# A change to a kernel

A Trainium2 kernel in raw Bass. Each change is traced through the code before it is run; then its result is given, and at the end why.

## The inputs

From the reference program:

~~~python
kernel_name = 'mk_decoder_preln_d4_seqx_r8_9bbc5f'
~~~

The reference program's inputs, by name, type and shape:

~~~text
x: float32 [8, 128, 128]
ctx_2048: float32 [8, 120, 256]
mask_BxS2_if0: int32 [8, 120]
mask_BxS2_ik0: int32 [8, 120]
L0_attn_W_Q: float32 [128, 128]
L0_attn_W_K: float32 [128, 128]
L0_attn_W_V: float32 [128, 128]
L0_attn_W_O: float32 [128, 128]
L0_xattn_W_in: float32 [128, 128]
L0_xattn_b_in: float32 [128]
L0_xattn_g_res: float32 [128]
L0_xattn_g_init: float32 [256]
L0_ffn_gate_w: float32 [128, 8]
L0_ffn_gate_b: float32 [8]
L0_ffn_w1: float32 [8, 128, 512]
L0_ffn_b1: float32 [8, 512]
L0_ffn_w2: float32 [8, 512, 128]
L0_ffn_b2: float32 [8, 128]
L1_attn_ln1_g: float32 [128]
L1_attn_ln1_b: float32 [128]
L1_attn_ln2_g: float32 [128]
L1_attn_ln2_b: float32 [128]
L1_attn_W1: float32 [128, 512]
L1_attn_b1: float32 [512]
L1_attn_W2: float32 [512, 128]
L1_attn_b2: float32 [128]
L1_xattn_b: float32 [1]
L1_ffn_router_w: float32 [8, 128]
L1_ffn_router_b: float32 [8]
L1_ffn_lang_w: float32 [4, 128]
L1_ffn_lang_b: float32 [4]
L1_ffn_w1: float32 [8, 128, 512]
L1_ffn_b1: float32 [8, 512]
L1_ffn_w2: float32 [8, 512, 128]
L1_ffn_b2: float32 [8, 128]
L2_attn_W_in: float32 [128, 512]
L2_attn_conv_w: float32 [4, 256, 256]
L2_attn_conv_b: float32 [256]
L2_attn_W_x: float32 [256, 96]
L2_attn_W_dt: float32 [64, 256]
L2_attn_b_dt: float32 [256]
L2_attn_A_log: float32 [256, 16]
L2_attn_D: float32 [256]
L2_attn_W_out: float32 [256, 128]
L2_xattn_Wq: float32 [128, 1024]
L2_xattn_Wkv: float32 [256, 2048]
L2_xattn_null_kv: float32 [2, 64]
L2_xattn_Wout: float32 [1024, 128]
L2_xattn_ln_scale: float32 [128]
L2_xattn_ln_bias: float32 [128]
L2_ffn_shared_w1: float32 [256, 128]
L2_ffn_shared_w2: float32 [128, 256]
L2_ffn_expert_w1: float32 [8, 256, 128]
L2_ffn_expert_w2: float32 [8, 128, 256]
L2_ffn_router_w: float32 [8, 128]
L2_ffn_ln_gamma: float32 [128]
L2_ffn_ln_beta: float32 [128]
L3_attn_w_qkv: float32 [128, 384]
L3_attn_w_out: float32 [128, 128]
L3_xattn_W_in: float32 [128, 128]
L3_xattn_b_in: float32 [128]
L3_xattn_g_res: float32 [128]
L3_xattn_g_init: float32 [256]
L3_ffn_Wg: float32 [128, 8]
L3_ffn_bg: float32 [8]
L3_ffn_W1: float32 [8, 128, 512]
L3_ffn_b1: float32 [8, 512]
L3_ffn_W2: float32 [8, 512, 128]
L3_ffn_b2: float32 [8, 128]
~~~

## The kernel

This version passes the check below. Parts that the changes do not touch are left out, as marked.

~~~python
from contextlib import ExitStack
import numpy as np
import concourse.bass as bass
from concourse import mybir
F32 = mybir.dt.float32
F32R = mybir.dt.float32r
BF16 = mybir.dt.bfloat16
I32 = mybir.dt.int32
U16 = mybir.dt.uint16
ACT = mybir.ActivationFunctionType
ALU = mybir.AluOpType
AX = mybir.AxisListType
P = 128
B, S, D = 8, 128, 128
TOK = B * S
M, CTX = 120, 256
LN_EPS = 1e-5
HALF = 512
DEPOOL_EPS = 0.001
NEG = -1e30
# ... lines 21 to 23 left out
        self.sem, self.total = sem, 0
# ... lines 25 to 30 left out
        self.sem, self.base = sem, base
    def upto(self, n):
        return self.sem, n + self.base
class Chain:
    def __init__(self, eng, sem):
        self.eng, self.sem, self.base, self.n = eng, sem, 0, 0
        self.i, self.per = None, 0
    def step(self, ins):
        ins.then_inc(self.sem, 1)
        self.n += 1
    def settle(self):
        if self.i is None:
            if self.base + self.n:
                self.eng.wait_ge(self.sem, self.base + self.n)
        else:
            self.eng.wait_ge(self.sem, self.i * self.per + (self.base + self.n))
    def link(self, ins):
        self.step(ins)
        self.settle()
# ... lines 50 to 54 left out
def strided(flat, n, step, width):
    return bass.AP(tensor=flat.tensor, offset=flat.offset, ap=[flat.ap[0], [step, n], [1, width]])
def bcast(ap, axis, n):
    new = ap.unsqueeze(axis)
# ... lines 59 to 61 left out
class Norm:
    def __init__(self, k, src=None, again=False, eps=LN_EPS):
# ... lines 64 to 67 left out
    def vector(self, dve):
        k = self.k
        k.dchain.settle()
        if self.again:
            total = dve.tensor_scalar(k.var_eps[:, :], k.mv[:, :, 1], 1.0 + self.eps, self.eps ** 2, ALU.mult, ALU.add)
# ... lines 73 to 76 left out
        for b in range(B):
            dve.tensor_scalar(k.xn[:, b, :], self.src[:, b, :], k.mv[:, b, 0:1], k.rstd[:, b:b + 1],
                              ALU.subtract, ALU.mult).then_inc(self.xn_ready.sem, 1)
# ... lines 80 to 84 left out
def token_stats(k, dve, src, bs):
    for b in bs:
        k.dchain.step(dve.bn_stats(k.bn[:, b, :], src[:, b, :]))
    k.dchain.settle()
    for b in bs:
        k.dchain.step(dve.bn_aggr(k.mv[:, b, :], k.bn[:, b, :]))
# ... lines 91 to 108 left out
class Attention:
    UNITS = 4
    def __init__(self, k, norm, turn, kind, setup=None):
        self.k, self.norm, self.turn, self.kind = k, norm, turn, kind
        self.setup = setup
# ... lines 114 to 119 left out
        self.v = k.ctx.rearrange("t (b n) -> t b n", b=B)[:, :, P:CTX] if kind == "context" else k.v_tok if self.proj else k.xn
        self.q_all = k.q_all if self.proj else k.xnT
# ... lines 122 to 144 left out
    def each(self, eng, step, aside=None):
        step(0, 0)
        with eng.Fori(0, B // 2 - 1) as i:
            step(i, 1)
            step(i + 1, 0)
        if aside:
            aside(eng)
        step(B // 2 - 1, 1)
# ... lines 153 to 155 left out
    def tensor(self, pe):
# ... lines 157 to 159 left out
        if self.setup:
            self.setup.tensor_counts(pe)
            k.arrived(pe, "masks")
# ... lines 163 to 175 left out
        def aside(pe):
            pe.wait_ge(*self.p_ready.upto(4 * B))
            self.setup.tensor_second(pe)
        self.each(pe, sequence, aside if self.setup else None)
        self.out(pe, B // 2, 0)
    def project(self, pe):
# ... lines 182 to 189 left out
        if self.setup:
            self.setup.tensor_index(pe)
# ... lines 192 to 202 left out
    def scores(self, pe, i, p, u):
# ... lines 204 to 211 left out
        if self.kind == "context":
            pe.matmul(out, k.ones, bcast(k.key_row[:, bass.ts(b, M)], 1, self.per), start=True, stop=False)
# ... lines 214 to 253 left out
    def vector(self, dve):
        k, c = self.k, self.k.dchain
        if self.proj:
            self.keys(dve)
        if self.kind == "rope":
            self.setup.vector_counts(dve)
        else:
# ... lines 261 to 264 left out
            self.query_key_parts(dve, c, 0, 0)
            self.key_blocks(dve, 0, 0)
# ... lines 267 to 278 left out
        if self.setup:
            self.setup.vector_second(dve)
# ... lines 281 to 298 left out
    def keys(self, dve):
# ... lines 300 to 307 left out
        for h in range(2):
            for j in range(2):
# ... lines 310 to 312 left out
                k.dchain.step(dve.tensor_tensor(four(k.terms[h][:, q]), four(k.ps[:, 4 * h + 2 * j, :]),
                                                bcast(k.cosT, 1, 4), ALU.mult))
                dve.tensor_tensor(four(k.terms[h][:, r]), four(k.ps[:, 4 * h + 2 * j + 1, :]),
                                  bcast(k.sinT, 1, 4), ALU.mult).then_inc(self.turned_qk.sem, 1)
    def maxima(self, dve, i, p, u):
        k, c = self.k, self.k.dchain
# ... lines 319 to 322 left out
        dve.tensor_scalar(k.nmx[p][:, hs], k.mx[p][:, hs], -self.scale, None, ALU.mult)\
            .then_inc(self.max_ready.sem, 1)
    def turned_weights(self, dve, i, p, u):
        k = self.k
        b = 2 * i + p
        dve.wait_ge(*self.pt_done.upto(4 * b + u + 1))
        dve.wait_ge(*self.av_even.upto(2 * b + u // 2))
        n = self.per * P
        dve.tensor_copy(k.pT[0][0:self.T, :, :].rearrange("t h q -> t (h q)")[:, 0:n],
                        k.ps[0:self.T, PT0, 0:n]).then_inc(self.ptv_ready.sem, 1)
    def sums(self, dve, i, p, u):
        k, c = self.k, self.k.dchain
        dve.wait_ge(*self.p_ready.upto(4 * (2 * i + p) + u + 1))
        hs = slice(u * self.per, (u + 1) * self.per)
        c.link(dve.tensor_reduce(k.total[p][:, hs], k.p[p][:, hs, 0:self.T], AX.X, ALU.add))
        dve.reciprocal(k.rec[p][:, hs], k.total[p][:, hs]).then_inc(self.rec_ready.sem, 1)
    def residual(self, dve, i, p):
        k = self.k
        b = 2 * i + p
        base, dst = (k.xn, k.r) if self.kind == "self" else (k.x, k.x)
        dve.wait_ge(*self.y_done.upto(b))
        dve.tensor_tensor(dst[:, b - 1, :], base[:, b - 1, :], k.ps[:, MB, 0:P], ALU.add).then_inc(self.res_done.sem, 1)
    def pool(self, pool):
        k, c = self.k, self.k.pchain
        pool.wait_ge(*self.turn.xT_ready.upto(1))
        for p in range(2):
            c.step(pool.memset(k.v_block[p][:, 0:self.H, :], 0.0))
        if self.kind == "rope":
            pool.wait_ge(*self.turn.xT_ready.upto(2))
            for h in range(2):
                for j, dst in enumerate((k.q_all, k.k_all)):
                    pool.wait_ge(*self.turned_qk.upto(2 * h + j + 1))
# ... lines 355 to 364 stand in the diff
        self.query_key_parts(pool, c, 0, 1)
        self.key_blocks(pool, 0, 1)
        if self.proj:
            pool.wait_ge(*self.v_ready.upto(2))
        self.values_of(pool, 0, 0)
        def sequence(i, p, keys=True, values=True):
            self.normalise(pool, i, p, 0)
            if keys:
                self.query_key_parts(pool, c, i + 1, p)
            self.normalise(pool, i, p, 1)
            if keys:
                self.key_blocks(pool, i + 1, p)
            self.normalise(pool, i, p, 2)
            if values:
                self.values_of(pool, *((i, 1) if p == 0 else (i + 1, 0)))
            self.normalise(pool, i, p, 3)
        sequence(0, 0)
        with pool.Fori(0, B // 2 - 2) as i:
            c.enter(i, 2 * 2 * (1 if self.k_all is self.q_all else 2))
            sequence(i, 1)
            sequence(i + 1, 0)
        c.leave(B // 2 - 2)
        sequence(B // 2 - 2, 1)
        for p in range(2):
            sequence(B // 2 - 1, p, keys=False, values=p == 0)
    def query_key_parts(self, eng, c, i, p):
        k = self.k
        b = 2 * i + p
        eng.wait_ge(*self.s_done.upto(0 if isinstance(b, int) and b == 0 else 8 * i + (4 * p - 4)))
        self.parts(eng, c, i, p, self.q_all, P, k.q_high[p], k.q_low[p])
        if self.k_all is not self.q_all:
            self.parts(eng, c, i, p, self.k_all, self.T, k.k_high, k.k_low)
    def key_blocks(self, eng, i, p):
        k = self.k
        hm = k.head_of4 if self.per == 4 else k.head_of2
        high, low = (k.q_high[p], k.q_low[p]) if self.k_all is self.q_all else (k.k_high[:, 0:self.T], k.k_low[:, 0:self.T])
        for part, block in ((high, k.kb_high[p]), (low, k.kb_low[p])):
            t = eng.tensor_tensor(block[:, 0:self.per, 0:self.T], bcast(part.bitcast(F32), 1, self.per),
                                   bcast(hm, 2, self.T), ALU.mult)
        t.then_inc(self.kv_ready.sem, 1)
# ... lines 405 to 415 left out
    def normalise(self, pool, i, p, u):
# ... lines 417 to 420 left out
        pool.tensor_tensor(w, w, bcast(k.rec[p][:, hs], 2, self.T), ALU.mult).then_inc(self.pn_ready.sem, 1)
    def scalar(self, act):
        if self.proj:
            self.values(act)
        if self.setup:
            self.setup.scalar_index(act)
        if self.kind == "packed":
            self.queries(act)
        if self.setup:
            self.setup.scalar_counts(act)
# ... lines 431 to 440 left out
        self.each(act, sequence, self.setup.scalar_second if self.setup else None)
# ... lines 442 to 447 left out
    def queries(self, act):
        k = self.k
        for h in range(2):
            act.wait_ge(*self.qk_done.upto(2 * h + 1))
            act.activation(k.q_all[:, h * HALF:(h + 1) * HALF], k.ps[:, 2 * h, :], ACT.Copy).then_inc(self.q_ready.sem, 1)
# ... lines 453 to 477 left out
class Experts:
# ... lines 479 to 556 left out
    def biases(self, pe):
# ... lines 558 to 561 left out
        k.arrived(pe, "b2")
# ... lines 563 to 645 left out
    def vector(self, dve, stats=True, between=None):
        k, c = self.k, self.k.dchain
# ... lines 648 to 688 left out
    def split(self, dve, v, high, low, at):
        cols = slice(at, at + HALF)
        self.k.dchain.link(dve.tensor_copy(high[:, cols], v[:, cols]))
# ... lines 692 to 696 left out
    def add(self, dve, i, p, h, acc):
# ... lines 698 to 701 left out
        if p == "shared" or self.kind == "dense":
            ins = dve.tensor_tensor(acc[:, 4 * h:4 * h + 4, :], acc[:, 4 * h:4 * h + 4, :],
                                    k.ps[:, 4 + h, :].rearrange("s (b d) -> s b d", d=D), ALU.add)
        else:
            for j in range(4):
                t = 4 * h + j
                ins = dve.scalar_tensor_tensor(acc[:, t, :], k.ps[:, 4 + h, j * P:(j + 1) * P],
                                               k.w[:, bass.ds(2 * i + (8 * t + p), 1)], acc[:, t, :],
                                               ALU.mult, ALU.add)
        ins.then_inc(self.acc_done.sem, 1)
    def route(self, dve):
        k, c = self.k, self.k.dchain
# ... lines 714 to 720 left out
        if self.kind == "gate":
# ... lines 722 to 725 left out
            dve.tensor_tensor(W, W, L, ALU.mult).then_inc(self.w_ready.sem, 1)
            dve.wait_ge(*self.w_ready.upto(1))
            return
        if self.kind == "gelu":
# ... lines 730 to 736 left out
            c.link(dve.tensor_tensor(k.lp[:, :, 0:4], G4, bcast(k.peak[:, :], 2, 4), ALU.mult))
            c.link(dve.tensor_tensor(G4, k.lp[:, :, 0:4], k.lp[:, :, 1:5], ALU.add))
            for half in range(2):
                v = k.logit[:, :, 4 * half:4 * half + 4]
                c.link(dve.scalar_tensor_tensor(v, G4, 0.1, v, ALU.mult, ALU.add))
# ... lines 742 to 745 left out
        c.step(dve.tensor_tensor(k.more[:, :, :, :], other, mine, ALU.is_gt))
        c.link(dve.tensor_tensor(k.same[:, :, :, :], other, mine, ALU.is_equal))
        c.link(dve.tensor_tensor(k.same[:, :, :, :], k.same[:, :, :, :], bcast(k.lower, 1, B), ALU.mult))
# ... lines 749 to 759 left out
        if self.kind == "gelu":
            c.link(dve.tensor_tensor(L, L, W, ALU.mult))
        c.link(dve.tensor_reduce(k.peak[:, :], L, AX.X, ALU.add))
        c.link(dve.reciprocal(k.peak[:, :], k.peak[:, :]))
        if self.kind == "gelu":
            dve.tensor_tensor(W, L, bcast(k.peak[:, :], 2, 8), ALU.mult).then_inc(self.w_ready.sem, 1)
            dve.wait_ge(*self.w_ready.upto(1))
        else:
            c.link(dve.tensor_tensor(W, W, bcast(k.peak[:, :], 2, 8), ALU.mult))
class Depool:
    def __init__(self, k, norm, turn, w_inT, setup=None):
        self.k, self.norm, self.turn, self.w_inT, self.setup = k, norm, turn, w_inT, setup
        self.y_done = k.sig["dp_y_done"].take(2)
    def tensor(self, pe):
        k = self.k
        for h in range(2):
            if self.setup:
                for b in range(4 * h, 4 * h + 4):
                    self.setup.pick(pe, h, b, k.patches0)
# ... lines 779 to 789 left out
    def vector(self, dve):
        k = self.k
        for h in range(2):
            dve.wait_ge(*self.y_done.upto(h + 1))
            k.dchain.link(dve.tensor_tensor(k.x[:, 4 * h:4 * h + 4, :], k.x[:, 4 * h:4 * h + 4, :],
                                            k.ps[:, h, :].rearrange("s (b d) -> s b d", d=D), ALU.add))
            token_stats(k, dve, k.x, range(4 * h, 4 * h + 4))
class AfterNorm:
    def __init__(self, k, gain, bias, eps=LN_EPS):
# ... lines 799 to 808 left out
    def vector(self, dve):
        k, c = self.k, self.k.dchain
        c.settle()
        dve.tensor_scalar(k.var_eps[:, :], k.mv[:, :, 1], self.eps, None, ALU.add).then_inc(self.var_ready.sem, 1)
        for b in range(B):
            c.step(dve.scalar_tensor_tensor(k.xn[:, b, :], k.r[:, b, :], k.mv[:, b, 0:1], self.gain, ALU.subtract, ALU.mult))
        dve.wait_ge(*self.rstd_ready.upto(1))
        dve.wait_ge(*self.bias_in.upto(1))
        c.settle()
        for b in range(B):
            c.step(dve.scalar_tensor_tensor(k.x[:, b, :], k.xn[:, b, :], k.rstd[:, b:b + 1], k.x[:, b, :], ALU.mult, ALU.add))
        c.settle()
        token_stats(k, dve, k.x, range(B))
class DenseStart:
# ... lines 823 to 825 left out
    def pool(self, pool):
        k = self.k
        pool.wait_ge(*self.norm.xn_ready.upto(B))
        k.pchain.link(pool.tensor_tensor(k.r[:, :, :], k.xn[:, :, :], bcast(k.ln1_g, 1, B), ALU.mult))
# ... lines 830 to 833 left out
class Mamba:
# ... lines 835 to 867 left out
    def tensor(self, pe, beside):
        k = self.k
        pe.wait_ge(*self.turn.xT_ready.upto(2))
        k.arrived(pe, "mamba")
        k.arrived(pe, "selectors")
# ... lines 873 to 943 left out
    def scalar(self, act):
# ... lines 945 to 966 left out
        k.arrived(act, "mamba")
        act.activation(k.a_exp[:, :, :], k.a_log[:, :, :], ACT.Exp).then_inc(self.a_exp.sem, 1)
        for c in range(2):
            act.wait_ge(*self.z_ready.upto(c + 1))
            k.achain.step(act.activation(k.sp[:, c, :], k.sp[:, c, :], ACT.Exp))
# ... lines 972 to 974 left out
        k.achain.settle()
# ... lines 976 to 996 left out
    def vector(self, dve):
        k, c_ = self.k, self.k.dchain
        dve.wait_ge(*self.a_exp.upto(1))
        c_.step(dve.tensor_scalar(k.a_neg[:, :], k.a_exp[:, :, :].rearrange("p c n -> p (c n)"), -1.0, None, ALU.mult))
        for c in range(2):
# ... lines 1002 to 1005 left out
            dve.scalar_tensor_tensor(k.sp[:, c, :], k.delta[:, c, :], -1.0, k.delta[:, c, :], ALU.mult, ALU.min)\
# ... lines 1007 to 1010 left out
        c_.step(dve.tensor_copy(k.bc3[32:64, :], k.rest[32:64, :]))
# ... lines 1012 to 1014 left out
        for c in range(2):
# ... lines 1016 to 1018 left out
            dve.tensor_tensor(k.du[:, c, :], k.delta[:, c, :], k.u[:, c, :], ALU.mult).then_inc(self.du_ready.sem, 1)
        dve.wait_ge(*self.du_ready.upto(2))
        for c in range(2):
            c_.step(dve.memset(k.dA[c][:, :, 0:1], 0.0))
            c_.step(dve.memset(self.last_of(c), 0.0))
        c_.settle()
        dve.sem_inc(self.started.sem, 1)
        dve.wait_ge(*self.started.upto(1))
        with dve.Fori(0, self.N) as n:
            for c in range(2):
                dve.wait_ge(*self.b_done.upto(n + 1))
                dve.wait_ge(*self.scanned[c].upto(n))
                dve.tensor_tensor(k.dbu[c][:, :], k.ps[:, 0:2, :].rearrange("p a n -> p (a n)"), k.du[:, c, :],
                                  ALU.mult).then_inc(self.dbu_done.sem, 1)
# ... lines 1033 to 1035 left out
                dve.tensor_tensor_scan(k.s[c][:, :], k.dA[c][:, :, :].rearrange("p b t -> p (b t)"), k.dbu[c][:, :],
                                       0.0, ALU.mult, ALU.add).then_inc(self.scanned[c].sem, 1)
        for c in range(2):
# ... lines 1039 to 1042 left out
            c_.link(dve.tensor_scalar(k.s_last[:, c, :], k.s_last[:, c, :], k.cols[:, j:j + 1], None, ALU.mult))
# ... lines 1044 to 1047 left out
            dve.tensor_tensor(k.yg[:, c, :], k.yg[:, c, :], k.gate[:, c, :], ALU.mult).then_inc(self.yg_ready.sem, 1)
# ... lines 1049 to 1053 left out
    def pool(self, pool):
        k = self.k
        pool.wait_ge(*self.turn.xT_ready.upto(2))
        k.arrived(pool, "mamba")
# ... lines 1058 to 1062 left out
        with pool.Fori(0, self.N // 2) as i:
            for q in range(2):
                n = 2 * i + q
                for c in range(2):
# ... lines 1067 to 1069 left out
                    pool.tensor_tensor(k.sC[c][:, :], k.s[c][:, :], k.cb[q][:, :], ALU.mult)\
                        .then_inc(self.sc_ready[c].sem, 1)
class WideCross:
# ... lines 1073 to 1103 left out
    def pool(self, pool):
        k = self.k
        pool.wait_ge(*self.turn.xT_ready.upto(2))
        k.arrived(pool, "null_k")
# ... lines 1108 to 1121 left out
    def normalise(self, pool, n, u):
# ... lines 1123 to 1125 left out
        pool.tensor_tensor(w, w, bcast(k.rec[0][:, 4 * u:4 * u + 4], 2, self.T), ALU.mult).then_inc(self.pn_ready.sem, 1)
    def tensor(self, pe):
# ... lines 1128 to 1135 left out
        k.arrived(pe, "null_v")
        with pe.Fori(0, B - 1) as b:
# ... lines 1138 to 1142 left out
            self.keys(pe, b + 1, 0)
# ... lines 1144 to 1149 left out
            self.keys(pe, b + 1, 1)
# ... lines 1151 to 1167 left out
    def first_keys(self, pe, h):
        k = self.k
        k.arrived(pe, "wide_cross")
# ... lines 1171 to 1184 left out
    def keys(self, pe, n, h):
# ... lines 1186 to 1247 left out
    def vector(self, dve):
        k, c = self.k, self.k.dchain
# ... lines 1250 to 1285 left out
    def maxima(self, dve, n, u):
# ... lines 1287 to 1290 left out
        k.dchain.link(dve.tensor_reduce(k.mx[0][:, hs], src, AX.X, ALU.max))
        dve.tensor_scalar(k.nmx[0][:, hs], k.mx[0][:, hs], -0.125, None, ALU.mult).then_inc(self.max_ready.sem, 1)
    def sums(self, dve, n, u):
# ... lines 1294 to 1296 left out
        k.dchain.link(dve.tensor_reduce(k.total[0][:, hs], k.p[0][:, hs, 0:self.T], AX.X, ALU.add))
# ... lines 1298 to 1370 left out
LOADS = {"x": 1, "first": 1, "l0": 6, "lens": 1, "rows": len(ROWS), "routers": 3, "gates": 2, "pool_consts": 1,
         "lower": 1, "masks": 1, "selectors": 1, "ctx": 1, "keys": 2, "wide": len(WIDE) + 4, "b2": 24, "bit": 11, "l3": 2, "mamba": 6, "null_k": 2,
         "wide_cross": 3, "null_v": 1}
def constants():
# ... lines 1375 to 1388 left out
    causal = np.where(off >= 0, 0.0, NEG)
    band = np.where(np.abs(off) <= 32, 0.0, NEG)
# ... lines 1391 to 1395 left out
class Setup:
    def __init__(self, k):
# ... lines 1398 to 1417 left out
        self.ms_ready = t("ms_ready", 1)
# ... lines 1419 to 1422 left out
        self.keyrow = t("keyrow", 1)
    def tensor_first(self, pe):
        k = self.k
        k.arrived(pe, "first")
        k.arrived(pe, "l0")
# ... lines 1428 to 1432 left out
    def tensor_index(self, pe):
        k = self.k
        pe.wait_ge(*self.idx_ready.upto(1))
        pe.transpose(k.ps[0:M, 1, 0:B], k.idx[0:B, :], k.ident[0:B, 0:B]).then_inc(self.idx_turned.sem, 1)
        pe.wait_ge(*self.idxT_ready.upto(1))
        pe.wait_ge(*self.flipped.upto(1))
    def scalar_first(self, act):
        k = self.k
        for j in range(2):
            act.wait_ge(*self.w_turned.upto(j + 1))
            n = 4 - 2 * j
            act.activation(k.wT[:, 4 * j:4 * j + n, :].rearrange("p j e -> p (j e)"), k.ps[:, PT0 + j, 0:n * P],
                           ACT.Copy).then_inc(self.w_ready.sem, 1)
    def scalar_index(self, act):
        k = self.k
        act.wait_ge(*self.idx_turned.upto(1))
        act.activation(k.idxT[0:M, :], k.ps[0:M, 1, 0:B], ACT.Copy).then_inc(self.idxT_ready.sem, 1)
    def vector_first(self, dve):
        k, c = self.k, self.k.dchain
        dve.wait_ge(*self.w_ready.upto(1))
        for j in range(2):
            src = k.wT[:, j, :].rearrange("p (h j) -> p h j", j=8)
            dst = k.w_flip[:, j, :].rearrange("p (h j) -> p h j", j=8)
            c.step(dve.tensor_scalar(dst[:, :, 0:4], src[:, :, 4:8], -1.0, None, ALU.mult))
            t = dve.tensor_copy(dst[:, :, 4:8], src[:, :, 0:4])
            c.step(t) if j == 0 else t.then_inc(self.flipped.sem, 1)
        k.arrived(dve, "lens")
        c.link(dve.tensor_copy(k.lens[:, :], k.lens_i[:, :]))
        c.link(dve.tensor_tensor_scan(k.cum[:, :], k.ones[0:B, 0:M], k.lens[:, :], 0.0, ALU.mult, ALU.add))
# ... lines 1462 to 1472 stand in the diff
        pe.transpose(k.ps[:, 0, 0:NROWS], k.rows[0:NROWS, :], k.ident[0:NROWS, 0:NROWS]).then_inc(self.small_turned.sem, 1)
        k.arrived(pe, "routers")
        pe.transpose(k.ps[:, 6, 0:20], k.router_rows[0:20, :], k.ident[0:20, 0:20]).then_inc(self.small_turned.sem, 1)
        pe.wait_ge(*self.edges_ready.upto(1))
        for b in range(B):
            m = pe.matmul(k.ps[:, 2, 2 * b:2 * b + 1], k.edges[0:M, b, :], k.ones[0:M, 0:1], start=True, stop=True)
        m.then_inc(self.count_done.sem, 1)
        k.arrived(pe, "pool_consts")
        pe.wait_ge(*self.edge_ready.upto(1))
        pe.matmul(k.ps[:, 3, 0:B], k.upto_here, k.edge[:, :], start=True, stop=True).then_inc(self.plug_done.sem, 1)
        pe.wait_ge(*self.small_ready.upto(2))
        pe.wait_ge(*self.plug_ready.upto(1))
    def scalar_counts(self, act):
        k = self.k
        act.wait_ge(*self.small_turned.upto(1))
        act.activation(k.cols[:, :], k.ps[:, 0, 0:NROWS], ACT.Copy).then_inc(self.small_ready.sem, 1)
        act.wait_ge(*self.small_turned.upto(2))
        act.activation(k.routerT[:, :], k.ps[:, 6, 0:20], ACT.Copy).then_inc(self.small_ready.sem, 1)
    def vector_counts(self, dve):
        k, c = self.k, self.k.dchain
        k.arrived(dve, "pool_consts")
        dve.wait_ge(*self.idxT_ready.upto(1))
# ... lines 1495 to 1513 stand in the diff
        dve.wait_ge(*self.plug_ready.upto(1))
        for b in range(B):
            t = dve.tensor_scalar(k.pick[:, b, :], k.iota[:, 0:M], k.plug[:, b:b + 1], None, ALU.is_equal)
        t.then_inc(self.pick_ready.sem, 1)
    def pool_counts(self, pool):
        k, c = self.k, self.k.pchain
        pool.wait_ge(*self.ms_ready.upto(1))
        c.link(pool.tensor_tensor(k.ctx_ms[0:M, :], k.ctx_ms[0:M, :], bcast(k.minus_half[0:M, 0], 1, B), ALU.pow))
        pool.tensor_tensor(k.ctx_n[0:M, :, :], k.ctx[0:M, :].rearrange("p (b c) -> p b c", c=CTX)[:, :, 0:D],
                           bcast(k.ctx_ms[0:M, :], 2, D), ALU.mult).then_inc(self.ctxn_ready.sem, 1)
    def tensor_second(self, pe):
        k = self.k
        k.arrived(pe, "ctx")
        for b in range(B):
            for c in range(2):
                j = 2 * b + c
                if j >= 8 and j % 4 == 0:
                    pe.wait_ge(*self.ctxT_ready.upto(j // 4 - 1))
                t = pe.transpose(k.ps[:, j // 4 % 2, j % 4 * P:j % 4 * P + M],
                                 k.ctx[0:M, b * CTX + c * P:b * CTX + (c + 1) * P], k.ident[0:M, 0:M])
                if j % 4 == 3:
                    t.then_inc(self.ctx_turned.sem, 1)
        pe.wait_ge(*self.pick_ready.upto(1))
        for b in range(B):
            t = pe.transpose(k.ps[0:M, 2 + b // 4, b % 4 * P:(b % 4 + 1) * P], k.pick[:, b, :], k.ident)
            if b % 4 == 3:
                t.then_inc(self.pick_turned.sem, 1)
        pe.wait_ge(*self.ctxn_ready.upto(1))
# ... lines 1542 to 1557 left out
        k = self.k
        for j in range(4):
            act.wait_ge(*self.ctx_turned.upto(j + 1))
            src = k.ps[:, j % 2, :].rearrange("p (b c t) -> p c b t", b=2, c=2)[:, :, :, 0:M]
            dst = k.ctxT[:, :, 2 * j * M:2 * (j + 1) * M].rearrange("p c (b t) -> p c b t", t=M)
            for c in range(2):
                t = act.activation(dst[:, c], src[:, c], ACT.Copy)
            t.then_inc(self.ctxT_ready.sem, 1)
        for h in range(2):
            act.wait_ge(*self.pick_turned.upto(h + 1))
            act.activation(k.pickT[0:M, h * HALF:(h + 1) * HALF], k.ps[0:M, 2 + h, :], ACT.Copy)\
                .then_inc(self.pickT_ready.sem, 1)
        for h in range(2):
            act.wait_ge(*self.pooled_done.upto(h + 1))
            act.activation(k.pooled3[:, 4 * h:4 * h + 4, :].rearrange("p b d -> p (b d)"), k.ps[:, 2 + h, :], ACT.Copy)\
                .then_inc(k.pooled_ready.sem, 1)
    def vector_second(self, dve):
        k, c = self.k, self.k.dchain
        k.arrived(dve, "wide")
        four = lambda v: v[0:M].rearrange("p (b d) -> p b d", d=D)
        for h in range(2):
            q = slice(h * HALF, (h + 1) * HALF)
            dve.wait_ge(*self.spread_done.upto(h + 1))
            for dst, g in ((k.patches0, "g_init0"), (k.patches3, "g_init3")):
                c.step(dve.tensor_tensor(four(dst[:, q]), four(k.ps[:, h, :]), bcast(k.wide[g][0:M], 1, 4), ALU.mult))
        c.settle()
        for dst, bias in ((k.patches0, "b_in0"), (k.patches3, "b_in3")):
            t = dve.tensor_tensor(four(dst), four(dst), bcast(k.wide[bias][0:M], 1, B), ALU.add)
            if bias == "b_in0":
# ... lines 1587 to 1592 stand in the diff
        t = lambda name, n: k.sig["bw_" + name].take(n)
        self.scale_ready = t("scale_ready", 1)
        self.rounded = t("rounded", 1)
        self.turned = t("turned", 9)
        self.in_sbuf = t("in_sbuf", 9)
    def vector(self, dve):
        k, c = self.k, self.k.dchain
        k.arrived(dve, "bit")
        for j, (raw, n, width) in enumerate(((k.bit_raw1, 18, P), (k.bit_raw2, 9, 2 * P))):
            sc = k.bit_scale[:, 18 * j:18 * j + n]
            c.link(dve.tensor_reduce(sc, raw[:, :, :], AX.X, ALU.add, apply_absolute_value=True))
            c.link(dve.tensor_scalar(sc, sc, 1.0 / width, 1e-5, ALU.mult, ALU.max))
        c.step(dve.tensor_scalar(k.bit_half[:, :], k.bit_scale[:, :], 0.5, None, ALU.mult))
        dve.tensor_scalar(k.bit_mhalf[:, :], k.bit_scale[:, :], -0.5, None, ALU.mult).then_inc(self.scale_ready.sem, 1)
    def pool(self, pool):
        k, c = self.k, self.k.pchain
        pool.wait_ge(*self.scale_ready.upto(1))
        for j, (raw, n, width) in enumerate(((k.bit_raw1, 18, P), (k.bit_raw2, 9, 2 * P))):
            for t in range(n):
                q = slice(18 * j + t, 18 * j + t + 1)
                scale, times = (k.bit_scale[:, q], ALU.mult) if j else (1.0, ALU.mult)
                c.step(pool.tensor_scalar(k.bit_up[:, 0:width], raw[:, t, :], k.bit_half[:, q], scale, ALU.is_gt, times))
                c.link(pool.tensor_scalar(k.bit_down[:, 0:width], raw[:, t, :], k.bit_mhalf[:, q], scale, ALU.is_lt, times))
                last = pool.tensor_tensor(raw[:, t, :], k.bit_up[:, 0:width], k.bit_down[:, 0:width], ALU.subtract)
                if j == 1 and t == n - 1:
                    last.then_inc(self.rounded.sem, 1)
                else:
                    c.link(last)
    def tensor(self, pe):
# ... lines 1622 to 1657 left out
class Kit:
    def arrived(self, eng, group):
        eng.wait_ge(self.loads[group], 16 * LOADS[group])
# ... lines 1661 to 1686 left out
def decoder(nc, a, out):
    ctx = ExitStack()
    with ctx:
        k = Kit()
        k.sig = {n: Signal(ctx.enter_context(nc.semaphore(n))) for n in SIGNALS}
        k.loads = {n: ctx.enter_context(nc.semaphore("ld_" + n)) for n in LOADS}
        k.ring_loaded = [Signal(ctx.enter_context(nc.semaphore(f"ring_loaded{p}"))) for p in range(2)]
        k.signs_copied = [Signal(ctx.enter_context(nc.semaphore(f"signs_copied{p}"))) for p in range(2)]
        preset = ctx.enter_context(nc.semaphore("preset"))
        stored = ctx.enter_context(nc.semaphore("stored"))
        chains = [ctx.enter_context(nc.semaphore(n)) for n in ("vector_chain", "scalar_chain", "pool_chain")]
# ... lines 1698 to 1701 left out
        keep = Arena(ctx.enter_context(nc.sbuf_tensor("keep", [P, KEEP_WORDS], F32)))
        work = Arena(ctx.enter_context(nc.sbuf_tensor("work", [P, WORK_WORDS], F32)))
        k.ps = ctx.enter_context(nc.psum_tensor("banks", [P, 8, HALF], F32))
# ... lines 1705 to 1714 left out
        k.mv, k.bn = keep.take(B, 2), keep.take(B, 6)
# ... lines 1716 to 1734 left out
        k.ctx, k.ctxT = keep.take(B * CTX), keep.take(2, B * M)
        k.pooled_raw = keep.take(B, D)
        k.key_row, k.key_b, k.null_k = keep.take(B * M), keep.take(1), keep.take(1)
# ... lines 1738 to 1746 left out
        at = keep.at
        k.bit_raw1, k.bit_raw2 = keep.take(18, P), keep.take(9, 2 * P)
        keep.rewind(at)
        k.wq, k.wkv, k.wout = keep.take(8 * P), keep.take(2, 2048), keep.take(8, D)
        rounded = Arena(ctx.enter_context(nc.sbuf_tensor("rounded", [P, ROUNDED_WORDS], F32R)))
        k.bit_w1T, parts = rounded.take(9 * 256), rounded.take(4 * HALF)
        k.signs = [rounded.take(2 * P) for _ in range(2)]
        rounded.rewind(0)
        k.q_high, k.q_low = ([rounded.take(P) for _ in range(2)] for _ in range(2))
        k.kb_high, k.kb_low = ([rounded.take(4, P) for _ in range(2)] for _ in range(2))
        k.k_high, k.k_low = (rounded.take(P) for _ in range(2))
        k.w1_high, k.w1_low = ([parts[:, (2 * j + p) * HALF:(2 * j + p + 1) * HALF] for p in range(2)] for j in range(2))
        k.x_parts, k.bit_x_parts = ([v[:, j * TOK:(j + 1) * TOK] for j in range(2)] for v in (k.bit_w1T, parts))
        k.p = [work.take(16, P) for _ in range(2)]
        k.pT = [work.take(4, P) for _ in range(2)]
        k.mx, k.nmx = ([work.take(16) for _ in range(2)] for _ in range(2))
        k.total, k.rec = ([work.take(16) for _ in range(2)] for _ in range(2))
        at = work.at
        k.terms = [v.rearrange("p h t -> p (h t)") for v in k.p]
        k.q_all, k.k_all, k.v_tok = work.take(TOK), work.take(TOK), work.take(B, D)
        k.oT = work.take(P)
        late = work.take(3 * P)
        k.upto_here, k.iota, k.filter = (late[:, j * P:(j + 1) * P] for j in range(3))
        k.idxT, k.edge, k.plug = work.take(B), work.take(B), work.take(B)
        k.ctx_mv, k.ctx_ms = work.take(B, 2), work.take(B)
        k.w_raw = k.terms[0][:, TOK:TOK + 6 * P].rearrange("p (a b) -> p a b", a=6)
        k.rows, k.router_rows = k.pT[1][:, 0, :], k.pT[1][:, 1, :]
        k.w_flip = k.pT[0][:, 0:2, :]
# ... lines 1775 to 1781 stand in the diff
        k.pooled3 = k.pooled_raw
        after_attention = work.at
        k.v_block = [work.take(16, P) for _ in range(2)]
        work.rewind(after_attention)
        k.hT = [work.take(4, HALF) for _ in range(2)]
        work.rewind(0)
        k.more, k.same, k.rank, k.wT_route = work.take(B, 8, 8), work.take(B, 8, 8), work.take(B, 8), work.take(P)
        k.bit_up, k.bit_down = work.take(2 * P), work.take(2 * P)
        work.rewind(at)
        k.cT, k.qT, k.woT = work.take(2, M), work.take(8, P), work.take(8, P)
        work.rewind(0)
        k.gate, k.u = work.take(2, TOK), work.take(2, TOK)
        k.delta, k.du, k_sC = work.take(2, TOK), work.take(2, TOK), work.take(2, TOK)
        at = work.at
        k.sp, s2 = work.take(2, TOK), work.take(2, TOK)
        end = work.at
        work.rewind(at)
        k.kT, k.wv = work.take(8, M + 1), work.take(16 * 64)
        work.rewind(at)
        k.upad = work.take(2, 8, 131)
        work.rewind(end)
        k.bc3 = work.take(TOK, dtype=BF16)[0:96, :]
        k.dA = [k.u[:, c, :].rearrange("p (b t) -> p b t", t=S) for c in range(2)]
        k.yg, k.dbu = k.du, [k.sp[:, c, :] for c in range(2)]
        k.s, k.sC = [s2[:, c, :] for c in range(2)], [k_sC[:, c, :] for c in range(2)]
        k.dlT, k.rest = s2[0:64, 0, :], s2[0:96, 1, :]
        k.cb = [k.xnT, k.r[:, :, :].rearrange("p b d -> p (b d)")]
        k.zeros = k.cb[1][:, 0:HALF]
        k.s_lasts = k.w1[0][:, 0:2 * 17 * B].rearrange("p (c n b) -> p c n b", c=2, b=B)
        k.wT_small = k.wT_route[0:64, :]
        setup = Setup(k)
# ... lines 1813 to 1815 left out
        l0_attn = Attention(k, n0, t0, "rope", setup)
        n1 = Norm(k, again=True)
        t1 = Turn(k, n1)
        l0_cross = Depool(k, n1, t1, k.wT[:, 4, :], setup)
# ... lines 1820 to 1858 left out
                eng.sem_inc(k.sig[signal].sem, n)
        block = ctx.enter_context(nc.Block())
        @block.sync
        def _(sp):
            issued = dict.fromkeys(LOADS, 0)
            def load(group, dst, src):
                sp.dma_start(dst, src).then_inc(k.loads[group], 16)
                issued[group] += 1
            def on_all(v):
                return bcast(v, 0, P)
            load("x", k.x, a["x"].rearrange("b s d -> s b d"))
            load("first", early, a["early"])
            for j, name in enumerate(("L0_attn_W_Q", "L0_attn_W_K", "L0_attn_W_V", "L0_attn_W_O", "L0_xattn_W_in",
                                      "L3_xattn_W_in")):
                load("l0", k.w_raw[:, j, :], a[name])
            load("lens", k.lens_i, a["mask_BxS2_if0"])
            row = lambda name, v, n: load("rows", k.rows[COL[name]:COL[name] + n, :], v)
            for name, v in (("relu_b1", "L0_ffn_b1"), ("gelu_b1", "L1_ffn_b1"), ("gate_b1", "L3_ffn_b1")):
                row(name, a[v].rearrange("e (c p) -> (e c) p", p=P), 32)
            for name, v, n in (("dense_b1", "L1_attn_b1", 4), ("g_res0", "L0_xattn_g_res", 1),
                               ("g_res3", "L3_xattn_g_res", 1), ("gamma", "L2_ffn_ln_gamma", 1),
                               ("beta", "L2_ffn_ln_beta", 1), ("conv_b", "L2_attn_conv_b", 2),
                               ("b_dt", "L2_attn_b_dt", 2), ("ssm_d", "L2_attn_D", 2),
                               ("ln1_g", "L1_attn_ln1_g", 1), ("ln1_b", "L1_attn_ln1_b", 1)):
                row(name, a[v].rearrange("(c p) -> c p", p=P), n)
            load("routers", k.router_rows[0:8, :], a["L1_ffn_router_w"])
            load("routers", k.router_rows[8:12, :], a["L1_ffn_lang_w"])
            load("routers", k.router_rows[12:20, :], a["L2_ffn_router_w"])
            load("pool_consts", late, a["late"][:, 0:3 * P])
# ... lines 1888 to 1895 stand in the diff
                                (24, 4, "L1_ffn_lang_b")):
                load("wide", bias[:, at:at + n], on_all(a[name]))
            for name, v in (("ln1_g", "L1_attn_ln1_g"), ("ln1_b", "L1_attn_ln1_b"), ("ln2_g", "L1_attn_ln2_g"),
                            ("ln2_b", "L1_attn_ln2_b"), ("dense_b2", "L1_attn_b2"), ("b_in0", "L0_xattn_b_in"),
                            ("b_in3", "L3_xattn_b_in"), ("g_init0", "L0_xattn_g_init"), ("g_init3", "L3_xattn_g_init"),
# ... lines 1901 to 1906 stand in the diff
            load("bit", k.bit_raw1[:, 0:2, :], a["L2_ffn_shared_w1"].rearrange("(c p) d -> p c d", p=P))
            for e in range(8):
                load("bit", k.bit_raw1[:, 2 + 2 * e:4 + 2 * e, :],
                     a["L2_ffn_expert_w1"][e].rearrange("(c p) d -> p c d", p=P))
            load("bit", k.bit_raw2[:, 0, :], a["L2_ffn_shared_w2"])
            load("bit", k.bit_raw2[:, 1:9, :], a["L2_ffn_expert_w2"].rearrange("e d f -> d e f"))
            load("selectors", halves.bitcast(U16)[:, 3 * P:], a["halves"][:, 3 * P:])
            load("l3", l3_qkv, a["L3_attn_w_qkv"])
            load("l3", k.l3_wo, a["L3_attn_w_out"])
            load("mamba", k.mb_win, a["L2_attn_W_in"])
            load("mamba", k.mb_conv, a["L2_attn_conv_w"].rearrange("k (c p) o -> p (k c) o", p=P))
            load("mamba", k.mb_wx, a["L2_attn_W_x"].rearrange("(c p) f -> p c f", p=P))
            load("mamba", k.mb_wdt, a["L2_attn_W_dt"])
            load("mamba", k.mb_wout, a["L2_attn_W_out"].rearrange("(c p) d -> p c d", p=P))
            load("mamba", k.a_log, a["L2_attn_A_log"].rearrange("(c p) n -> p c n", p=P))
            for h in range(2):
                load("null_k", k.null_k[64 * h:64 * h + 64, :], a["L2_xattn_null_kv"][0].unsqueeze(1))
            l0_ffn.sync(sp, a["L0_ffn_w1"], a["L0_ffn_w2"])
            l1_dense.sync(sp, a["L1_attn_W1"], a["L1_attn_W2"])
            l1_ffn.sync(sp, a["L1_ffn_w1"], a["L1_ffn_w2"])
            sp.wait_ge(*bits.in_sbuf.upto(9))
            load("wide_cross", k.wq, a["L2_xattn_Wq"])
            load("wide_cross", k.wkv, a["L2_xattn_Wkv"].rearrange("(e p) f -> p e f", p=P))
            load("wide_cross", k.wout, a["L2_xattn_Wout"].rearrange("(c p) d -> p c d", p=P))
            l2_cross.sync(sp, a["L2_xattn_null_kv"][1:2])
            issued["null_v"] += 1
            l3_ffn.sync(sp, a["L3_ffn_W1"], a["L3_ffn_W2"])
            for h in range(2):
                sp.wait_ge(*l3_ffn.acc_done.upto(l3_ffn.items - 1 + h))
# ... lines 1936 to 1940 left out
        def _(pe):
            credit(pe, "tensor")
            pe.wait_ge(preset, PRESETS)
            setup.tensor_first(pe)
# ... lines 1945 to 1948 left out
            k.arrived(pe, "gates")
# ... lines 1950 to 1954 left out
            t6.tensor(pe)
            pe.wait_ge(*setup.keyrow.upto(1))
            l1_cross.tensor(pe)
            t7.tensor(pe)
            l1_ffn.tensor(pe)
            bits.tensor(pe)
            t8.tensor(pe)
            l2_mamba.tensor(pe, l2_cross)
            t9.tensor(pe)
            l2_cross.tensor(pe)
            t11.tensor(pe)
            l2_ffn.tensor(pe)
            t12.tensor(pe)
            k.arrived(pe, "l3")
            l3_attn.tensor(pe)
            l3_cross.tensor(pe)
            t14.tensor(pe)
            l3_ffn.tensor(pe)
        @block.vector
        def _(dve):
            k.dchain = Chain(dve, chains[0])
            credit(dve, "vector")
            dve.wait_ge(preset, PRESETS)
            k.arrived(dve, "x")
            token_stats(k, dve, k.x, range(B))
            n0.vector(dve)
            setup.vector_first(dve)
            l0_attn.vector(dve)
# ... lines 1983 to 1988 stand in the diff
            n3.vector(dve)
            l1_attn.vector(dve)
            n4.vector(dve)
            l1_dense.vector(dve, between=l1_start)
            l1_after.vector(dve)
            n6.vector(dve)
            l1_cross.vector(dve)
            n7.vector(dve)
            l1_ffn.vector(dve)
            n8.vector(dve)
            l2_mamba.vector(dve)
            n9.vector(dve)
            l2_cross.vector(dve)
            l2_after.vector(dve)
            n11.vector(dve)
            l2_ffn.vector(dve)
            n12.vector(dve)
            l3_attn.vector(dve)
            n13.vector(dve)
            l3_cross.vector(dve)
            n14.vector(dve)
            l3_ffn.vector(dve, stats=False)
        @block.scalar
        def _(act):
            k.achain = Chain(act, chains[1])
            credit(act, "scalar")
            act.wait_ge(preset, PRESETS)
            setup.scalar_first(act)
            t0.scalar(act)
            l0_attn.scalar(act)
            act.wait_ge(*setup.small_ready.upto(2))
# ... lines 2020 to 2044 left out
        def _(pool):
            k.pchain = Chain(pool, chains[2])
            credit(pool, "pool")
            for v, value in ((k.minus_half, -0.5), (k.ones, 1.0), (k.key_row, 0.0), (bias[:, 28:36], 0.0),
# ... lines 2049 to 2088 left out
~~~

## The check

Each version is built for the chip and then run in the instruction-level simulator with its race detector on. The run must end, and the outputs must be finite and agree with the reference within bounds. A version can fail by a data race, a semaphore race, a deadlock, NaN or inf, wrong values, a read of memory that it has not written, or a refusal by the build. The simulator fills memory that was never written with NaN and refuses most reads of bytes that still belong to an earlier tile.

## Change 1, to the kernel above

~~~diff
--- before.py
+++ after.py
@@ -355,10 +355,12 @@
                     c.step(pool.tensor_tensor(dst[:, h * HALF:(h + 1) * HALF],
                                               k.terms[h][:, 2 * j * HALF:(2 * j + 1) * HALF],
                                               k.terms[h][:, (2 * j + 1) * HALF:(2 * j + 2) * HALF], ALU.add))
+                if h == 0:
+                    c.settle()
+                    self.query_key_parts(pool, c, 0, 0)
+                    self.key_blocks(pool, 0, 0)
         c.settle()
         if self.kind == "rope":
-            self.query_key_parts(pool, c, 0, 0)
-            self.key_blocks(pool, 0, 0)
             self.setup.pool_counts(pool)
         else:
             pool.wait_ge(*self.kv_ready.upto(1))
@@ -1462,11 +1464,16 @@
         c.link(dve.tensor_scalar(k.cum[:, :], k.cum[:, :], -1.0, None, ALU.add))
         c.link(dve.tensor_scalar(k.lens[:, :], k.cum[:, :], 0.0, float(S), ALU.is_lt, ALU.mult))
         dve.tensor_tensor(k.idx[:, :], k.cum[:, :], k.lens[:, :], ALU.add).then_inc(self.idx_ready.sem, 1)
-        k.arrived(dve, "keys")
-        c.link(dve.tensor_copy(k.key_row[0:1, :], k.key_mask[:, :]))
-        c.link(dve.tensor_scalar(k.key_row[0:1, :], k.key_row[0:1, :], -1.0, -NEG, ALU.add, ALU.mult))
-        dve.tensor_scalar(k.key_row[0:1, :], k.key_row[0:1, :], k.key_b[0:1, 0:1], None, ALU.add)\
-            .then_inc(self.keyrow.sem, 1)
+        k.arrived(dve, "ctx")
+        for b in range(B):
+            c.step(dve.bn_stats(k.bn[0:M, b, :], k.ctx[0:M, b * CTX:(b + 1) * CTX]))
+        c.settle()
+        for b in range(B):
+            c.step(dve.bn_aggr(k.ctx_mv[0:M, b, :], k.bn[0:M, b, :]))
+        c.settle()
+        c.link(dve.tensor_tensor(k.ctx_ms[0:M, :], k.ctx_mv[0:M, :, 0], k.ctx_mv[0:M, :, 0], ALU.mult))
+        dve.scalar_tensor_tensor(k.ctx_ms[0:M, :], k.ctx_ms[0:M, :], LN_EPS, k.ctx_mv[0:M, :, 1], ALU.add, ALU.add)\
+            .then_inc(self.ms_ready.sem, 1)
     def tensor_counts(self, pe):
         k = self.k
         k.arrived(pe, "rows")
@@ -1495,19 +1502,9 @@
         for b in range(B):
             t = dve.tensor_scalar(k.edges[0:M, b, :], k.iota[0:M, :], k.idxT[0:M, b:b + 1], None, ALU.is_equal)
         t.then_inc(self.edges_ready.sem, 1)
-        k.arrived(dve, "ctx")
-        for b in range(B):
-            c.step(dve.bn_stats(k.bn[0:M, b, :], k.ctx[0:M, b * CTX:(b + 1) * CTX]))
-        c.settle()
-        for b in range(B):
-            c.step(dve.bn_aggr(k.ctx_mv[0:M, b, :], k.bn[0:M, b, :]))
         dve.wait_ge(*self.count_done.upto(1))
         dve.tensor_scalar(k.edge[:, :], k.ps[:, 2, 0:2 * B].rearrange("p (b o) -> p b o", o=2)[:, :, 0], 1.0, None, ALU.min)\
             .then_inc(self.edge_ready.sem, 1)
-        c.settle()
-        c.link(dve.tensor_tensor(k.ctx_ms[0:M, :], k.ctx_mv[0:M, :, 0], k.ctx_mv[0:M, :, 0], ALU.mult))
-        dve.scalar_tensor_tensor(k.ctx_ms[0:M, :], k.ctx_ms[0:M, :], LN_EPS, k.ctx_mv[0:M, :, 1], ALU.add, ALU.add)\
-            .then_inc(self.ms_ready.sem, 1)
         dve.wait_ge(*self.plug_done.upto(1))
         c.link(dve.tensor_scalar(k.plug[:, :], k.ps[:, 3, 0:B], -1.0, 0.0, ALU.add, ALU.max))
         dve.tensor_scalar(k.plug[:, :], k.plug[:, :], float(M - 1), None, ALU.min).then_inc(self.plug_ready.sem, 1)
@@ -1587,6 +1584,13 @@
                 c.step(t)
             else:
                 t.then_inc(self.spread_ready.sem, 1)
+    def vector_mask(self, dve):
+        k, c = self.k, self.k.dchain
+        k.arrived(dve, "keys")
+        c.link(dve.tensor_copy(k.key_row[0:1, :], k.key_mask[:, :]))
+        c.link(dve.tensor_scalar(k.key_row[0:1, :], k.key_row[0:1, :], -1.0, -NEG, ALU.add, ALU.mult))
+        dve.tensor_scalar(k.key_row[0:1, :], k.key_row[0:1, :], k.key_b[0:1, 0:1], None, ALU.add)\
+            .then_inc(self.keyrow.sem, 1)
 class BitWeights:
     def __init__(self, k):
         self.k = k
@@ -1775,7 +1779,7 @@
         k.l0_qk = [k.wT[:, 0, :], k.w_flip[:, 0, :], k.wT[:, 1, :], k.w_flip[:, 1, :]]
         k.edges = k.xn
         k.lens, k.cum, k.idx, lens = (k.k_all[0:B, j * M:(j + 1) * M] for j in range(4))
-        k.lens_i, k.key_mask = lens.bitcast(I32), k.q_all[0:1, 0:B * M].bitcast(I32)
+        k.lens_i, k.key_mask = lens.bitcast(I32), k.key_row[0:1, :].bitcast(I32)
         k.pick = k.pooled_raw.rearrange("p b t -> p (b t)")[:, 0:B * M].rearrange("p (b t) -> p b t", b=B)
         k.ctx_n, k.patches3 = k.r, k.r.rearrange("p b d -> p (b d)")
         k.pickT, k.patches0 = k.terms[0][:, 0:TOK], k.terms[0][:, TOK:2 * TOK]
@@ -1888,8 +1892,6 @@
             load("lower", lower, a["late"][:, 3 * P:3 * P + 64])
             load("masks", halves.bitcast(U16)[:, 0:3 * P], a["halves"][:, 0:3 * P])
             load("ctx", k.ctx[0:M, :].rearrange("s (b c) -> s b c", c=CTX), a["ctx_2048"].rearrange("b s c -> s b c"))
-            load("keys", k.key_mask, a["mask_BxS2_ik0"].rearrange("b s -> (b s)").unsqueeze(0))
-            load("keys", k.key_b[0:1, :], a["L1_xattn_b"].unsqueeze(0))
             load("gates", gates[:, 0, :], a["L0_ffn_gate_w"])
             load("gates", gates[:, 1, :], a["L3_ffn_Wg"])
             for at, n, name in ((0, 8, "L0_ffn_gate_b"), (8, 8, "L1_ffn_router_b"), (16, 8, "L3_ffn_bg"),
@@ -1901,6 +1903,8 @@
                             ("ln_scale", "L2_xattn_ln_scale"), ("ln_bias", "L2_xattn_ln_bias")):
                 load("wide", k.wide[name], on_all(a[v][0:D]))
             sp.wait_ge(preset, PRESETS)
+            load("keys", k.key_mask, a["mask_BxS2_ik0"].rearrange("b s -> (b s)").unsqueeze(0))
+            load("keys", k.key_b[0:1, :], a["L1_xattn_b"].unsqueeze(0))
             for j, name in enumerate(("L0_ffn_b2", "L1_ffn_b2", "L3_ffn_b2")):
                 for t in range(B):
                     load("b2", blocks[8 * t:8 * t + 8, j, t * D:(t + 1) * D], a[name])
@@ -1983,6 +1987,7 @@
             n1.vector(dve)
             l0_cross.vector(dve)
             n2.vector(dve)
+            setup.vector_mask(dve)
             k.arrived(dve, "wide")
             k.arrived(dve, "lower")
             l0_ffn.vector(dve, between=bits)
~~~

### Trace

1. Hunks in order.
 - Pool, rope branch: `query_key_parts(pool, c, 0, 0)` and `key_blocks(pool, 0, 0)` move inside the `h` loop at `h == 0`, after a new `c.settle()`. They touch `q_all`, `k_all`, `q_high[0]`, `q_low[0]`, `k_high`, `k_low`, `kb_*[0]` and `kv_ready`.
 - `vector_first`: the key-row arithmetic goes, and the context statistics come in (`bn`, `ctx_mv`, `ctx_ms`, `ms_ready`).
 - `vector_counts`: the same statistics and two settles go.
 - New `vector_mask`: the key-row arithmetic and `keyrow`.
 - `key_mask` now aliases `key_row[0:1, :]` instead of `q_all`.
 - Sync: the two "keys" loads move behind `sp.wait_ge(preset, PRESETS)`.
 - Vector block: `setup.vector_mask(dve)` after `n2.vector`.

2. Do the early parts read finished data? At h=0, j=0,1 Pool waits `turned_qk.upto(1)` and then 2, and adds into `q_all` and `k_all` columns 0..511 by `c.step`. The new `c.settle()` waits for both. Parts for b=0 need 128 columns of each, which are inside 0..511. `s_done.upto(0)` passes at once. The parts still precede the blocks as before, and the chain gets the same number of steps before `c.enter`. Closed by the new settle.

3. `kv_ready` = 1 now precedes the h=1 adds. Who relied on it covering them? `k.terms` is a view of `k.p`, so softmax output in `p[0]` lands on `terms[0]` and in `p[1]` on `terms[1]`. At value 1, `terms[0]` has been read in full: the settle follows both h=0 adds. `terms[1]` is still needed by h=1. The p=1 unit takes the second increment, from `key_blocks(pool, 0, 1)`, which stands after the outer `c.settle()`. So `p[1]` follows the h=1 adds, and the weaker first signal covers exactly the buffer used first.

4. Could the scores hit PSUM banks that `keys` still reads for h=1 (banks 4 to 7)? `sequence` on PE stands after `setup.tensor_counts(pe)`, which waits `edges_ready` and `plug_ready`. DVE increments `edges_ready` in `vector_counts`, after `self.keys(dve)`. The Trainium skill's PSUM page calls VectorE's queue strict FIFO, but its VectorE page warns that this is no data-visibility fence between its ops. Here the later `plug` path also passes a `c.link` that settles the chain count. The two transposes to banks 0 and 6 come earlier in `tensor_counts`; what frees those banks is in the left-out end of `project`, and no printed line there hangs on `kv_ready`. No fault shown.

5. Does Pool's extra work close a cycle? Between h=0 and h=1 Pool waits only on its own chain and `s_done` at 0. DVE's `keys` for h=1 waits on left-out lines, but the printed Pool adds of h=0 are not what frees PSUM. No cycle appears.

6. `k_high` and `k_low` are single. The blocks of (0,0) read them, and parts (0,1) overwrite them after the h=1 adds, the outer settle and `pool_counts`. More lies between than before, on the same partitions.

7. Statistics in `vector_first`: is `bn` free? `token_stats` for `k.x` ends with `bn_aggr` steps, and `Norm.vector` opens with `k.dchain.settle()`. So `bn` is free, and `mv` is not touched. `k.arrived(dve, "ctx")` waits for a load issued before the preset wait, so it cannot block. Eight stats, settle, eight aggregates, settle, link, then the op raising `ms_ready` to 1: each read has its wait. `ctx_mv` and `ctx_ms` are own slices of `work`; later overlays come later.

8. `ms_ready` rises earlier, so is `ctx_n` (`k.r`) written too early? Pool reaches `pool_counts` only after `turned_qk` 4. The printed writers of `k.r` are a "self" residual, `patches3` behind `spread_done`, and later layers. The only early reader is PE after `ctxn_ready`. Closed.

9. Removed settles in `vector_counts`: `edge` depends on `count_done`, not the chain. `plug` is written by `c.link` and then read. `edges` rests on `idxT_ready`. Nothing lost.

10. Key mask: Pool presets `key_row` to 0.0, and sync waits `preset` before the DMA, so the mask lands after the memset; partitions 1..127 stay zero. "keys" still gets 2 loads, 32 = 16 * 2. `tensor_copy` reads int32 and writes fp32 at identical 4-byte addresses. The VectorE page warns about partial overlap under two-port modes; here each element overwrites only itself. The following ops are linked, and the last raises `keyrow`.

11. `keyrow` timing: PE waits for it just before `l1_cross.tensor`. DVE raises it before `l0_ffn.vector`, and needs only the "keys" loads, whose sync queue is past `preset`. No cycle. `q_all` now has no DMA writer, which removes one hazard.

12. The riskiest new access is ACT writing `p[0]` while Pool still does h=1 adds; the h=0 settle and the p split of `terms` close it. All printed lines hold; a hidden wait around banks 0 and 6 is the residue. Forecast: it passes.

Verdict before the run: it passes the check (chance of passing: 85 in 100).

### Result

The version passed the check.

## Why change 1 passed

A near version failed with a data race:

~~~text
RaceCondition: Single-core race (core 0)
WRITE(work) without proper synchronization with prior op WRITE(work) that updates ld_keys to 16, but this WRITE only waited on ld_keys >= 0. The prior op is SDMA packets on HWDGE queue of SP (qSPDynamicHW) engines 0 (#29 on engine 0).
Prior Instruction I-81 :  SP DMACopy out=[dt.int32@work_set+5248:[[14848, 1], [1, 960]]] in=[dt.int32@in_mask_BxS2_ik0_dram_set:[[960, 1], [1, 960]]] queue=qSPDynamicHW mode=Copy oob_is_err=True cce_op=AluOpType.bypass single_packet=False ant_dge_precooked=True  update:S[ld_keys]+=16
[cut]
~~~

From that version to this one:

~~~diff
--- before.py
+++ after.py
@@ -1780,5 +1780,5 @@
         k.edges = k.xn
         k.lens, k.cum, k.idx, lens = (k.k_all[0:B, j * M:(j + 1) * M] for j in range(4))
-        k.lens_i, k.key_mask = lens.bitcast(I32), k.q_all[0:1, 0:B * M].bitcast(I32)
+        k.lens_i, k.key_mask = lens.bitcast(I32), k.key_row[0:1, :].bitcast(I32)
         k.pick = k.pooled_raw.rearrange("p b t -> p (b t)")[:, 0:B * M].rearrange("p (b t) -> p b t", b=B)
         k.ctx_n, k.patches3 = k.r, k.r.rearrange("p b d -> p (b d)")
@@ -1893,6 +1893,4 @@
             load("masks", halves.bitcast(U16)[:, 0:3 * P], a["halves"][:, 0:3 * P])
             load("ctx", k.ctx[0:M, :].rearrange("s (b c) -> s b c", c=CTX), a["ctx_2048"].rearrange("b s c -> s b c"))
-            load("keys", k.key_mask, a["mask_BxS2_ik0"].rearrange("b s -> (b s)").unsqueeze(0))
-            load("keys", k.key_b[0:1, :], a["L1_xattn_b"].unsqueeze(0))
             load("gates", gates[:, 0, :], a["L0_ffn_gate_w"])
             load("gates", gates[:, 1, :], a["L3_ffn_Wg"])
@@ -1906,4 +1904,6 @@
                 load("wide", k.wide[name], on_all(a[v][0:D]))
             sp.wait_ge(preset, PRESETS)
+            load("keys", k.key_mask, a["mask_BxS2_ik0"].rearrange("b s -> (b s)").unsqueeze(0))
+            load("keys", k.key_b[0:1, :], a["L1_xattn_b"].unsqueeze(0))
             for j, name in enumerate(("L0_ffn_b2", "L1_ffn_b2", "L3_ffn_b2")):
                 for t in range(B):
~~~

The place most easily broken is the key mask, because its first reader moves from `vector_first` to `vector_mask`, after `n2.vector(dve)`.

In the passing kernel the mask landed in `q_all`, and `k.arrived(dve, "keys")` plus the copy stood before `self.keys(dve)`. Pool's adds into `q_all` wait for `turned_qk`, so they came after both the DMA and its reader.

The near version moved the wait but kept the early DMA into `q_all`. The message names it: 960 int32 at `work_set+5248`. The two `p`, two `pT` and eight 16-word statistics arrays take 4096 + 1024 + 128 = 5248 words, so this is `q_all`. The unordered second write is likely a Pool add into `q_all`; its name is cut. Had the add followed the DMA, the later reader would also have found projections instead of the mask (not run).

Here `key_mask` is `k.key_row[0:1, :]`. That buffer is preset to 0.0, so the mask load also had to move behind `sp.wait_ge(preset, PRESETS)`. The copy is in place, element on element, and `k.arrived(dve, "keys")` waits for 32. The rule comes from the message: a write over a DMA's bytes needs proper synchronization with that DMA, for instance a wait on its semaphore.

On a chip. No chip run of this version is shown, and a pass in the simulator leaves that open.

The trace in hindsight. The forecast was right. Steps 10 and 11 decided it: the mask lands after the memset, and `q_all` has no DMA writer left. Recounted: 2 loads give 32, `turned_qk` reaches 4, and `s_done` for (0,1) is 0. 

Step 11 only remarks that the alias "removes one hazard" and does not trace what ordered the old DMA before Pool's adds; step 12 names `p[0]` as riskiest instead.

Step 3 rests on a `kv_ready` wait in left-out lines, step 4 on the end of `project`, and step 10 on left-out lines that raise `preset` after the memset. The pass settles these doubts for the simulator's detector.

To carry over. When a change moves a wait on a load to a later place, check every writer that reuses the load's destination for an ordering that came only through that wait. If the destination moves too, check that the load follows the new buffer's preset.
